# A change to a kernel

A Trainium2 kernel in raw Bass. Each change is traced through the code before it is run; then its result is given, and at the end why.

## The inputs

The reference program's inputs, by name, type and shape:

~~~text
x: float32 [8, 256, 256]
ctx_1024: float32 [8, 120, 256]
L0_ffn_w1_w: float32 [1024, 256]
L0_ffn_w1_s: float32 [1024]
L0_ffn_w2_w: float32 [1024, 256]
L0_ffn_w2_s: float32 [1024]
L0_ffn_h1_w: float32 [1024, 1024]
L0_ffn_h1_s: float32 [1024]
L0_ffn_h2_w: float32 [1024, 1024]
L0_ffn_h2_s: float32 [1024]
L0_ffn_w3_w: float32 [256, 1024]
L0_ffn_w3_s: float32 [256]
~~~

## The kernel

This version passes the check below. Parts that the changes do not touch are left out, as marked.

~~~python
import concourse.bass as bass
from concourse import mybir
from contextlib import ExitStack
NB = 8
TB = 256
D = 256
S = 120
F = 1024
NT = 4
TT = 512
NC = 2
EPS = 1e-5
NP = 7
ORDER = {0: (0, 5, 1, 2, 3, 4, 6), 1: (0, 1, 2, 3, 4, 5, 6)}
FRESH = {0: (0, 1), 1: (0, 1, 5)}
BLOCK = {0: 0, 5: 1, 6: 3}
STORED = {2: 0, 3: 1, 4: 2, 1: 3}
FILLED = {(0, 0): 0, (0, 1): 28, (0, 2): 56, (1, 0): 72, (1, 1): 100, (1, 2): 128, (2, 0): 144}
ENTRIES = {(0, 0): 0, (0, 1): 7, (0, 2): 14, (1, 0): 15, (1, 1): 22, (1, 2): 29}
RING = 8
WRING = 3
SMALL = 1.0 / 32
GUARDS = 6
TURN = ((4, 5, 6, 7, 0, 1), (6, 7, 0, 1, 4, 5))
TURN0 = (6, 7, 0, 1, 4, 5)
FIRST = (0, 1, 4, 5)
SETS = ((6, 7, 0, 1), (2, 3, 4, 5))
SPIN = (18, 1, 1, 2)
def xattn_ffn(nc, x, ctx_tok, ctx_feat, w12, h1, h2, w3, cols, s3, out):
    f32, f32r, u16, i32 = mybir.dt.float32, mybir.dt.float32r, mybir.dt.uint16, mybir.dt.int32
    bf16, f16 = mybir.dt.bfloat16, mybir.dt.float16
    ALU, ACT = mybir.AluOpType, mybir.ActivationFunctionType
    AX = mybir.AxisListType
    ctx = ExitStack()
    with ctx:
        def sb(name, shape, dt, where=ctx):
            return where.enter_context(nc.sbuf_tensor(name, shape, dt))
        def sem(name):
            return ctx.enter_context(nc.semaphore(name))
        ident = sb("ident", [128, 128], f32)
        ones = sb("ones", [128, 1], f32)
        mhalf = sb("mhalf", [128, 2], f32)
        sc = sb("sc", [128, 32], f32)
        s3b = sb("s3b", [128, D], f32)
        fl = sb("fl", [128, 22 + GUARDS], f32)
        mag = sb("mag", [128, 24], f32)
        most = sb("most", [128, 3], f32)
        ft = sb("ft", [1, 2], f32)
        spare = sb("spare", [128, 2], f32)
        pad = sb("pad", [128, 256], bf16)
        early = ExitStack()
        with early:
            gw = {n: sb(f"g_{n}", sh, f32, early) for n, sh in
                  (("w1", [128, 2, F]), ("w2", [128, 2, F]), ("h1", [128, 4, 4, 512]), ("h2", [128, 4, 4, 512]),
                   ("w3", [128, 8, D]))}
            gx = sb("gx", [128, 2, D], f32, early)
            gct = sb("gct", [S, D], f32, early)
            gcf = sb("gcf", [128, 2, S], f32, early)
            gst = sb("gst", [128, 2, 6], f32, early)
            gmv = sb("gmv", [128, 2, 2], f32, early)
# ... lines 61 to 70 left out
        xs = sb("xs", [128, 16, D], f32)
        H = [sb("H0", [128, 8, 2, TT], f32), sb("H1", [128, 8, 2, TT], f32)]
        TH = sb("TH", [128, RING, TT], f16)
        TL = sb("TL", [128, RING, TT], f32r)
        WR = [sb(f"WR{i}", [128, 4 * 512], f32r) for i in range(WRING)]
        WB = [sb(f"WB{i}", [128, 4 * 512], bf16) for i in range(WRING)]
        W12 = sb("W12", [128, 2, 2, 2, 512], f32r)
        X = sb("X", [128, 2, 2, 2, TT], f32r)
        SLY = sb("SLY", [128, 4, TT], f32)
        SL, Y = SLY[:, 0:2, :], SLY[:, 2:4, :]
        ct = sb("ct", [128, 2, 2, D], f32)
        cf = sb("cf", [128, 2, 2, 2, S], f32)
        xn = [sb(f"xn{i}", [128, 2, 2, D], f32) for i in range(2)]
        xt = sb("xt", [128, 2, 2, TB], f32)
        gl = sb("gl", [S, 2, TB], f32)
        hh = sb("hh", [S, 2, TB], f32)
        st = sb("st", [128, 2, 4, 2, 9], f32)
        mv = sb("mv", [128, 2, 4, 2, 2], f32)
        rs = sb("rs", [128, 2, 4, 2], f32)
        wS = {n: nc.dram_tensor(f"blocks_{n}", [len(STORED), 128, 4, 512], bf16, kind="Internal").ap() for n in ("h1", "h2")}
        P = [ctx.enter_context(nc.psum_tensor(f"P{i}", [128, 512], f32)) for i in range(8)]
        s_x0 = [sem("s_in0a"), sem("s_in0b")]
# ... lines 93 to 97 left out
        s_w12 = [sem(f"s_w12{i}") for i in range(2)]
        s_raw = [sem(f"s_raw{i}") for i in range(4)]
        s_comb = sem("s_comb")
        s_S = [sem(f"s_S{i}") for i in range(4)]
        s_w = [sem(f"s_w{i}") for i in range(WRING)]
        s_wb = [sem(f"s_wb{i}") for i in range(WRING)]
        s_conv, s_th = sem("s_conv"), sem("s_th")
        s_q, s_qa, s_most, s_gd = sem("s_q"), sem("s_qa"), sem("s_most"), sem("s_gd")
        s_chk = [sem(f"s_chk{i}") for i in range(4)]
        s_id, s_one, s_mh, s_eps, s_pad = sem("s_id"), sem("s_one"), sem("s_mh"), sem("s_eps"), sem("s_pad")
        s_st = [sem("s_st1"), sem("s_st2")]
        s_mv = [sem("s_mv1"), sem("s_mv2")]
        s_rs = [sem("s_rs1"), sem("s_rs2")]
        s_xn = [sem("s_xn1"), sem("s_xn2")]
        s_tr = [sem("s_tr1"), sem("s_tr2")]
        s_xt, s_gl, s_X0 = sem("s_xt"), sem("s_gl"), sem("s_X0")
        s_s, s_o = sem("s_s"), sem("s_o")
        e_mv, e_rs, e_xn, e_tr, e_xt, e_s = (sem(f"e_{n}") for n in ("mv", "rs", "xn", "tr", "xt", "s"))
        e_gl, e_h, e_o, e_x2, e_X0 = (sem(f"e_{n}") for n in ("gl", "h", "o", "x2", "X0"))
        s_h, s_x2, s_X1 = sem("s_h"), sem("s_x2"), sem("s_X1")
        s_mm1, s_sl, s_g = sem("s_mm1"), sem("s_sl"), sem("s_g")
        s_td, s_hi, s_lo, s_tf, s_pre = sem("s_td"), sem("s_hi"), sem("s_lo"), sem("s_tf"), sem("s_pre")
        s_p, s_sn, s_cd, s_ge = sem("s_p"), sem("s_sn"), sem("s_cd"), sem("s_ge")
        s_m4, s_y, s_y2, s_out = sem("s_m4"), sem("s_y"), sem("s_y2"), sem("s_out")
        s_ab, s_fl, s_fp, s_ft = sem("s_ab"), sem("s_fl"), sem("s_fp"), sem("s_ft")
        g_w, g_in, g_out = sem("g_w"), sem("g_in"), sem("g_out")
        g_st, g_mv, g_ve, g_rs, g_xn, g_tr = (sem(f"g_{n}") for n in ("st", "mv", "ve", "rs", "xn", "tr"))
        g_xt, g_s, g_gl, g_h, g_o, g_x2 = (sem(f"g_{n}") for n in ("xt", "s", "gl", "h", "o", "x2"))
        g_m, g_sl, g_A, g_B, g_C, g_m3, g_y, g_y2 = (sem(f"g_{n}") for n in ("m", "sl", "A", "B", "C", "m3", "y", "y2"))
        x_v = x.rearrange("(b p j) d -> b p j d", j=2, p=128)
        out_v = out.rearrange("(b p j) d -> b p j d", j=2, p=128)
        def side(b):
            return P[2 + b % 2]
        def piece(j):
            return P[(2, 5)[j]]
        def half_done(eng, j, early, n, late):
            if j == 0:
                eng.wait_ge(early, n)
            else:
                eng.wait_ge(late, 1)
        def gate_no(t, m, p=1):
            return 8 * p + m if t == 0 else 8 + 8 * t + m
        def bank1(t, i, p=1):
            return P[(TURN0 if (t, p) == (0, 0) else TURN[t % 2])[i % 6]]
        def tokens1(t, p):
            return slice(p * TB, (p + 1) * TB) if t == 0 else slice(0, TT)
        LOWER_FIRST = {(0, 2), (0, 4)} | {(1, p) for p in (0, 2, 4, 6)}
        def nth(L, s):
            return ORDER[L].index(s)
        def fill(c, L, s, kk):
            return FILLED[c, L] + 4 * nth(L, s) + kk
        def fill4(c, half, k):
            return FILLED[c, 2] + 8 * (1 - half) + k
        def source(c, L):
            return H[(c + L) % 2]
        def target(c, L):
            return H[(c + L + 1) % 2]
        def layer_no(c, L):
            return 2 * c + L
        def bank(c, L, s, m):
            if L == 0 and s in (0, 5):
                return P[FIRST[m]]
            return P[SETS[(s + L) % 2][m]]
        def entry(c, L, s):
            return ENTRIES[c, L] + nth(L, s)
        def product_done(eng, c, L, s, m):
            if m < 3:
                eng.wait_ge(s_p, 3 * (7 * layer_no(c, L) + nth(L, s)) + m + 1)
            else:
                eng.wait_ge(s_th if (L, s) in LOWER_FIRST else s_tf, fill(c, L, s, 3) + 1)
        def consumed(eng, t, i, p=1):
            eng.wait_ge((s_sl, s_g)[i % 2], gate_no(t, i // 2, p) + 1)
        def consumed_last(eng, t, n):
            consumed(eng, t, max(i for i in range(16) if TURN[t % 2][i % 6] == n))
        KEPT = {0: 0, 1: 4, 2: 8}
        ADDED = {(0, 0): 0, (0, 1): 8, (1, 0): 20, (1, 1): 28}
        TOTAL = {(0, 1): 0, (1, 1): 4, (0, 0): 8}
        def kept(eng, c, L, s, m):
            eng.wait_ge(s_sn, 12 * layer_no(c, L) + KEPT[s] + m + 1)
        def added(eng, c, L, blk, m):
            eng.wait_ge(s_cd, ADDED[c, L] + TOTAL[blk] + m + 1)
        MADE = 1
        def weights_in(eng, r):
            if r == MADE:
                eng.wait_ge(s_conv, 2)
            else:
                eng.wait_ge(s_w[r % WRING], 16 * (r // WRING + (0 if r % WRING == MADE else 1)))
        def upper_weights_in(eng, r):
            eng.wait_ge(s_wb[r % WRING], 16 * (r // WRING + 1))
        GELU = ({(0, 0): 0, (0, 1): 4, (1, 1): 8, (1, 0): 12}, {(0, 1): 0, (1, 1): 4, (0, 0): 8, (1, 0): 12})
        def gelu_done(eng, c, L, k, half):
            eng.wait_ge(s_ge, 16 * (2 * c + L) + GELU[L][k // 4, half] + k % 4 + 1)
        def source_ready(eng, c, L, k, half):
            if L == 0:
                eng.wait_ge(s_g, gate_no(2 * c + half, k) + 1)
            else:
                gelu_done(eng, c, 0, k, half)
        PLAIN = {0: (0, 0), 3: (1, 1), 5: (1, 0)}
        SUMS = {1: ((0, 1), (0, 0), (0, 0), 0), 2: ((1, 1), (0, 0), (0, 0), 4), 6: ((1, 0), (0, 0), (0, 0), 8),
                4: ((1, 1), (0, 1), (0, 1), 12)}
        def tile(buf, block, kk):
            return buf[:, 4 * block[0] + kk, block[1], :]
        PAIRS = ((0, 0), (0, 1), (1, 1), (1, 0))
        def raw(p):
            L, a = PAIRS[p]
            return H[L][:, 4 * a:4 * a + 4, 1, :].bitcast(bf16)
        def raw_left(eng, p):
            eng.wait_ge(s_S[p], 16)
        def operand(c, L, s, kk):
            return tile(source(c, L), PLAIN[s] if s in PLAIN else SUMS[s][2], kk)
        TESTS = 22
        BESIDE = {(0, 0, 6): (0, 1), (0, 1, 0): (2,), (0, 1, 1): (3,), (0, 1, 2): (4,), (0, 1, 3): (5,),
# ... lines 210 to 213 left out
        def beside(c, L, s):
            return BESIDE.get((c, L, s), ())
        def tested(i):
            if i < 9:
                n = 2 + i % 2
            elif i < 13:
                n = 1 - i % 2
            else:
                n = (2, 3, 0, 1)[(i - 13) % 4]
            if n >= 2:
                return (SL, Y)[n - 2].rearrange("p a t -> p (a t)")
            return (xn[0], xt)[n][:, :, :, :].rearrange("p a b d -> p (a b d)")
        def reuse_upper(eng, r):
            c, L = max(at for at, n in ENTRIES.items() if n <= r)
            if L < 2:
                eng.wait_ge(s_th, FILLED[c, L] + 4 * (r - ENTRIES[c, L]) + 4)
            else:
                eng.wait_ge(s_th, FILLED[c + 1, 0])
        def reuse(eng, r):
            c, L = max(at for at, n in ENTRIES.items() if n <= r)
            if L < 2:
                eng.wait_ge(s_tf, FILLED[c, L] + 4 * (r - ENTRIES[c, L]) + 4)
            else:
                eng.wait_ge(s_tf, FILLED[c + 1, 0])
# ... lines 238 to 240 left out
            def load_x(b):
                eng.dma_start(xs[:, 2 * b:2 * b + 2, :], x_v[b]).then_inc(s_x[b], 16)
            def load_cf(t):
                if t >= 2:
                    eng.wait_ge(s_s, 2 * (t - 1))
                eng.dma_start(cf[:, t % 2, :, :, :], ctx_feat[:, t, :, :, :]).then_inc(s_cf[t], 16)
            def load_ct(t):
                if t >= 2:
                    eng.wait_ge(s_o, 2 * (t - 1))
                eng.dma_start(ct[:, t % 2, :, :], ctx_tok[:, 2 * t:2 * t + 2, :]).then_inc(s_ct[t], 16)
            def sums_out(p):
                eng.wait_ge(s_comb, 4 * (p + 1))
                L, a = PAIRS[p]
                dst = wS[("h1", "h2")[L]][:, :, 2 * a:2 * a + 2, :].rearrange("s p k o -> p s (k o)")
                eng.dma_start(dst, raw(p)).then_inc(s_S[p], 16)
# ... lines 256 to 333 left out
        def _(eng):
            eng.memset(mhalf[:, :], -0.5).then_inc(s_mh, 1)
            eng.memset(ident[:, :], 0.0).then_inc(s_id, 1)
            eng.wait_ge(s_id, 1)
            eng.affine_select(out=ident[:, :], in_=ident[:, :], compare_op=ALU.not_equal, fill=1.0,
# ... lines 339 to 341 left out
            def rstd(norm, b):
                eng.wait_ge(s_mv[norm], b + 1)
                eng.tensor_tensor(rs[:, norm, b % 4, :], mv[:, norm, b % 4, :, 1], mhalf[:, :], ALU.pow).then_inc(s_rs[norm], 1)
            def rstd_half(norm, j):
                half_done(eng, j, e_mv, norm + 1, s_mv[norm])
                eng.tensor_tensor(rs[:, norm, 0, j:j + 1], mv[:, norm, 0, j, 1:2], mhalf[:, 0:1],
                                  ALU.pow).then_inc(e_rs if j == 0 else s_rs[norm], 1)
            def load_w12(i):
                eng.dma_start(W12[:, i, :, :, :], w12[:, i, :, :, :]).then_inc(s_w12[i], 16)
            def place(r):
                return WR[r % WRING][:, :]
            def upper_place(r):
                return WB[r % WRING][:, :]
            def load_block(r, w, blk):
                if r >= WRING:
                    reuse(eng, r - WRING)
                eng.dma_start(place(r).rearrange("p (k o) -> p k o", k=4), w[:, :, blk, :]).then_inc(s_w[r % WRING], 16)
            def load_upper_block(r, w, blk):
                if r >= WRING:
                    reuse_upper(eng, r - WRING)
                eng.dma_start(upper_place(r).rearrange("p (k o) -> p k o", k=4), w[:, :, blk, :]).then_inc(s_wb[r % WRING], 16)
            def load_w(c, L, s):
                load_upper_block(entry(c, L, s), (h1, h2)[L], BLOCK[s])
                load_block(entry(c, L, s), (h1, h2)[L], BLOCK[s])
            def load_w3(c):
                r = ENTRIES[c, 2]
                reuse_upper(eng, r - WRING)
                eng.dma_start(upper_place(r).rearrange("p (k o) -> p k o", k=8), w3).then_inc(s_wb[r % WRING], 16)
                reuse(eng, r - WRING)
                eng.dma_start(place(r).rearrange("p (k o) -> p k o", k=8), w3).then_inc(s_w[r % WRING], 16)
            def load_raw(p):
                L, a = PAIRS[p]
                for k in range(2):
                    eng.dma_start(raw(p)[:, :, k * 512:(k + 1) * 512], (h1, h2)[L][:, 2 * a + k, :, :]).then_inc(s_raw[p], 16)
            def load_sum(c, L, s):
                r = entry(c, L, s)
                if r >= WRING:
                    reuse_upper(eng, r - WRING)
                for p in range(4):
                    if PAIRS[p][0] == L:
                        eng.wait_ge(s_S[p], 16)
                eng.dma_start(upper_place(r), wS[("h1", "h2")[L]][STORED[s]].rearrange("p k o -> p (k o)")).then_inc(s_wb[r % WRING], 16)
                if r >= WRING:
                    reuse(eng, r - WRING)
                eng.dma_start(place(r), wS[("h1", "h2")[L]][STORED[s]].rearrange("p k o -> p (k o)")).then_inc(s_w[r % WRING], 16)
            rstd_half(0, 0)
            rstd_half(0, 1)
            for i in range(2):
                load_w12(i)
            rstd(0, 1)
            eng.wait_ge(s_rs[0], 2)
            eng.tensor_scalar(xn[0][:, 1, 0, :], xs[:, 2, :], mv[:, 0, 1, 0, 0:1], rs[:, 0, 1, 0:1],
                              ALU.subtract, ALU.mult).then_inc(e_xn, 1)
            rstd_half(1, 0)
            rstd_half(1, 1)
            rstd(1, 1)
            load_upper_block(0, h1, BLOCK[0])
            rstd(0, 2)
            load_upper_block(MADE, h1, BLOCK[5])
            load_block(0, h1, BLOCK[0])
            load_raw(0)
            rstd(0, 3)
# ... lines 404 to 440 left out
            with eng.If(v != 0):
                for b in range(NB):
                    for norm in range(2):
                        n = 2 * b + norm + 1
                        eng.wait_ge(g_mv, n)
                        eng.tensor_scalar(grs[:, :], gmv[:, :, 1], EPS, None, ALU.add).then_inc(g_ve, 1)
                        eng.wait_ge(g_ve, n)
                        eng.tensor_tensor(grs[:, :], grs[:, :], mhalf[:, :], ALU.pow).then_inc(g_rs, 1)
        @block.scalar
        def _(eng):
            def magnitude(i):
                eng.wait_ge(s_chk[i % 4], 16 * (i // 4 + 1))
                eng.activation(tested(i), tested(i), ACT.Abs).then_inc(s_ab, 1)
            def table(func):
                eng.activation(spare[:, :], mhalf[:, :], func)
            def copy_t(b):
                eng.wait_ge(s_tr[0], b + 1)
                if b >= 2:
                    eng.wait_ge(s_s, b - 1)
                eng.activation(xt[:, b % 2, :, :], side(b)[:, :].rearrange("p (c t) -> p c t", c=2),
                               ACT.Copy).then_inc(s_xt, 1)
            def act_s(b):
                eng.wait_ge(s_s, b + 1)
                if b >= 2:
                    eng.wait_ge(s_h, b - 1)
                eng.activation(gl[:, b % 2, :], side(b)[0:S, 0:TB], ACT.Gelu_apprx_tanh).then_inc(s_gl, 1)
            def first(b):
                t = b // 2
                eng.wait_ge(s_tr[1], b + 1)
                if t >= 2 and b % 2 == 0:
                    eng.wait_ge(s_mm1, 16 * t)
                eng.activation(X[:, t % 2, 0, :, (b % 2) * TB:(b % 2 + 1) * TB],
                               side(b)[:, :].rearrange("p (c t) -> p c t", c=2), ACT.Copy).then_inc(s_X0, 1)
            def copy_half(j):
                half_done(eng, j, e_tr, 1, s_tr[0])
                eng.activation(xt[:, 0, :, j * 128:(j + 1) * 128], piece(j)[:, 0:TB].rearrange("p (c t) -> p c t", c=2),
                               ACT.Copy).then_inc(e_xt if j == 0 else s_xt, 1)
            def act_half(j):
                half_done(eng, j, e_s, 1, s_s)
                eng.activation(gl[:, 0, j * 128:(j + 1) * 128], piece(j)[0:S, 0:128],
                               ACT.Gelu_apprx_tanh).then_inc(e_gl if j == 0 else s_gl, 1)
            def first_half(j):
                half_done(eng, j, e_tr, 2, s_tr[1])
                eng.activation(X[:, 0, 0, :, j * 128:(j + 1) * 128], piece(j)[:, 0:TB].rearrange("p (c t) -> p c t", c=2),
                               ACT.Copy).then_inc(e_X0 if j == 0 else s_X0, 1)
            def silu(t, m, p=1):
                g = gate_no(t, m, p)
                eng.wait_ge(s_mm1, 2 * g + 1)
                if g >= 2:
                    eng.wait_ge(s_g, g - 1)
                if (t, m) == (2, 0):
                    eng.wait_ge(s_fl, 9)
                at = tokens1(t, p)
                eng.activation(SL[:, g % 2, at], bank1(t, 2 * m, p)[:, at], ACT.Silu, scale=sc[:, m:m + 1]).then_inc(s_sl, 1)
            def hi(c, L, s, kk):
                f = fill(c, L, s, kk)
                if s in PLAIN:
                    source_ready(eng, c, L, 4 * PLAIN[s][0] + kk, PLAIN[s][1])
                else:
                    eng.wait_ge(s_td, 16 * layer_no(c, L) + SUMS[s][3] + kk + 1)
                if f >= RING:
                    eng.wait_ge(s_th, f - RING + 1)
                    eng.wait_ge(s_lo, f - RING + 1)
                eng.activation(TH[:, f % RING, :], operand(c, L, s, kk), ACT.Copy).then_inc(s_hi, 1)
            def hi4(c, half, k):
                f = fill4(c, half, k)
                gelu_done(eng, c, 1, k, half)
                eng.wait_ge(s_th, f - RING + 1)
                eng.wait_ge(s_lo, f - RING + 1)
                eng.activation(TH[:, f % RING, :], target(c, 1)[:, k, half, :], ACT.Copy, scale=SMALL).then_inc(s_hi, 1)
            def make_rounded(half):
                eng.wait_ge(s_wb[MADE], 16)
                at = slice(half * 1024, (half + 1) * 1024)
                eng.activation(WR[MADE][:, at], WB[MADE][:, at], ACT.Copy).then_inc(s_conv, 1)
            def snap(c, L, s, m):
                to = ({0: (1, 0), 1: (1, 1), 2: (0, 1)}, {0: (0, 0), 1: (1, 0), 2: (0, 1)})[L][s]
                product_done(eng, c, L, s, m)
                if (c, L, s) in ((0, 0, 1), (0, 0, 2)):
                    raw_left(eng, s + 1)
                eng.activation(tile(target(c, L), to, m), bank(c, L, s, m)[:, :], ACT.Copy).then_inc(s_sn, 1)
            def put_back(c, m):
                consumed_last(eng, 2 * c + 1, SETS[0][m])
                eng.activation(bank(c, 0, 2, m)[:, :], tile(target(c, 0), (1, 0), m), ACT.Copy).then_inc(s_pre, 1)
            def gelu(c, L, blk, m):
                col = 16 + 8 * L + 4 * blk[0] + m
# ... lines 526 to 601 left out
            def layer1(t):
                for m in range(8 if t == 0 else 0):
                    silu(0, m, 0)
                    if m == 4:
                        first(1)
                    if m == 6:
                        copy_t(2)
                for m in range(8):
                    silu(t, m)
                    if t == 0 and m == 5:
                        copy_t(3)
                    if t == 2 and m in (3, 4):
                        copy_t(3 + m)
                    if t % 2 == 0 and m % 2 == 1:
                        hi(t // 2, 0, 0, m // 2)
                    if t % 2 == 1 and 3 <= m <= 6:
                        hi(t // 2, 0, 1, m - 3)
                    if (t, m) in BESIDE1:
                        magnitude(BESIDE1[t, m])
            table(ACT.Gelu_apprx_tanh)
            copy_half(0)
            copy_half(1)
            act_half(0)
            act_half(1)
            copy_t(1)
            act_s(1)
            first_half(0)
            first_half(1)
            table(ACT.Silu)
            eng.wait_ge(s_sc, 16)
            layer1(0)
            early_products(0)
            layer1(1)
            late_products(0)
            for c in range(NC):
                square(c)
                gelu(c, 1, (1, 0), 0)
                gelu(c, 1, (1, 0), 1)
# ... lines 640 to 662 left out
            with eng.If(v != 0):
                for b in range(NB):
                    eng.wait_ge(g_tr, 2 * b + 1)
                    eng.activation(gxt[:, :, :], P[0][:, :].rearrange("p (c t) -> p c t", c=2), ACT.Copy).then_inc(g_xt, 1)
                    eng.wait_ge(g_s, b + 1)
                    eng.activation(ggl[:, :], P[1][0:S, 0:TB], ACT.Gelu_apprx_tanh).then_inc(g_gl, 1)
                    eng.wait_ge(g_tr, 2 * b + 2)
                    eng.activation(gX[:, :, :], P[0][:, :].rearrange("p (c t) -> p c t", c=2), ACT.Copy).then_inc(g_xt, 1)
                    for m in range(8):
                        eng.wait_ge(g_m, 24 * b + m + 1)
                        eng.activation(gSL[:, :], P[3][:, 0:TB], ACT.Silu, scale=sc[:, m:m + 1]).then_inc(g_sl, 1)
                    for n, (dst, done) in enumerate(((gB, g_B), (gA, g_C))):
                        for m in range(8):
                            eng.wait_ge(g_m, 24 * b + 8 + 8 * n + m + 1)
                            col = 16 + 8 * n + m
                            eng.activation(dst[:, m, :], P[3][:, 0:TB], ACT.Gelu, scale=sc[:, col:col + 1]).then_inc(done, 1)
        @block.vector
        def _(eng):
            def stats(norm, b):
                spread(norm, b)
                gather(norm, b)
            def spread(norm, b):
                if norm == 0:
                    eng.wait_ge(s_x[b], 16)
                for j in range(2):
                    eng.bn_stats(st[:, norm, b % 4, j, 0:6], xs[:, 2 * b + j, :]).then_inc(s_st[norm], 1)
            def gather(norm, b):
                eng.wait_ge(s_st[norm], 2 * b + 2)
                for j in range(2):
                    last = eng.bn_aggr(mv[:, norm, b % 4, j, :], st[:, norm, b % 4, j, :])
                last.then_inc(s_mv[norm], 1)
            def scale(norm, b):
                if b >= 2:
                    eng.wait_ge(s_tr[norm], b - 1)
                eng.wait_ge(s_mv[norm], b + 1)
                eng.wait_ge(s_rs[norm], b + 1)
                for j in range(1 if (norm, b) == (0, 1) else 0, 2):
                    eng.tensor_scalar(xn[norm][:, b % 2, j, :], xs[:, 2 * b + j, :], mv[:, norm, b % 4, j, 0:1],
                                      rs[:, norm, b % 4, j:j + 1], ALU.subtract, ALU.mult).then_inc(s_xn[norm], 1)
            def stats_half(j):
                eng.wait_ge(s_x0[j], 16)
                eng.bn_stats(st[:, 0, 0, j, 0:6], xs[:, j, :]).then_inc(s_st[0], 1)
                eng.wait_ge(s_st[0], j + 1)
                eng.bn_aggr(mv[:, 0, 0, j, :], st[:, 0, 0, j, :]).then_inc(e_mv if j == 0 else s_mv[0], 1)
            def spread_half(j):
                half_done(eng, j, e_x2, 1, s_x2)
                eng.bn_stats(st[:, 1, 0, j, 0:6], xs[:, j, :]).then_inc(s_st[1], 1)
            def gather_half(j):
                eng.wait_ge(s_st[1], j + 1)
                eng.bn_aggr(mv[:, 1, 0, j, :], st[:, 1, 0, j, :]).then_inc(e_mv if j == 0 else s_mv[1], 1)
            def scale_half(norm, j):
                half_done(eng, j, e_mv, norm + 1, s_mv[norm])
                half_done(eng, j, e_rs, norm + 1, s_rs[norm])
                eng.tensor_scalar(xn[norm][:, 0, j, :], xs[:, j, :], mv[:, norm, 0, j, 0:1], rs[:, norm, 0, j:j + 1],
                                  ALU.subtract, ALU.mult).then_inc(s_xn[norm], 1)
            def gate_half(j):
                half_done(eng, j, e_gl, 1, s_gl)
                at = slice(j * 128, (j + 1) * 128)
                eng.tensor_tensor(hh[:, 0, at], piece(j)[0:S, 0:128], gl[:, 0, at],
                                  ALU.mult).then_inc(e_h if j == 0 else s_h, 1)
            def add_half(j):
                half_done(eng, j, e_o, 1, s_o)
                done = e_x2 if j == 0 else s_x2
                eng.tensor_tensor(xs[:, j, :], piece(j)[:, 0:D], xs[:, j, :], ALU.add).then_inc(done, 1)
            def second_half(j):
                half_done(eng, j, e_X0, 1, s_X0)
                at = slice(j * 128, (j + 1) * 128)
                last = eng.tensor_tensor(X[:, 0, 1, :, at], piece(j)[:, 0:TB].rearrange("p (c t) -> p c t", c=2),
                                         X[:, 0, 0, :, at].bitcast(f32), ALU.subtract)
                if j == 1:
                    last.then_inc(s_X1, 1)
            def gate(b):
                eng.wait_ge(s_gl, b + 1)
                if b >= 2:
                    eng.wait_ge(s_o, b - 1)
                eng.tensor_tensor(hh[:, b % 2, :], side(b)[0:S, 0:TB], gl[:, b % 2, :], ALU.mult).then_inc(s_h, 1)
            def resid(b):
                add_in(b)
                stats(1, b)
            def add_in(b):
                eng.wait_ge(s_o, b + 1)
                r = xs[:, 2 * b:2 * b + 2, :]
                eng.tensor_tensor(r, side(b)[:, :].rearrange("p (j d) -> p j d", j=2), r, ALU.add).then_inc(s_x2, 1)
                eng.wait_ge(s_x2, b + 1)
            def second(b):
                t = b // 2
                eng.wait_ge(s_X0, b + 1)
                at = slice((b % 2) * TB, (b % 2 + 1) * TB)
                eng.tensor_tensor(X[:, t % 2, 1, :, at], side(b)[:, :].rearrange("p (c t) -> p c t", c=2),
                                  X[:, t % 2, 0, :, at].bitcast(f32), ALU.subtract).then_inc(s_X1, 1)
            def both(t, m, p=1):
                g = gate_no(t, m, p)
                eng.wait_ge(s_mm1, 2 * g + 2)
                eng.wait_ge(s_sl, g + 1)
                if t == 1 and m % 4 == 0:
                    raw_left(eng, m // 4)
                at = tokens1(t, p)
                eng.scalar_tensor_tensor(out=source(t // 2, 0)[:, m, t % 2, at], in0=bank1(t, 2 * m + 1, p)[:, at],
                                         scalar=sc[:, 8 + m:9 + m], in1=SL[:, g % 2, at],
                                         op0=ALU.mult, op1=ALU.mult).then_inc(s_g, 1)
            def add(c, L, s, kk):
                one, two, to, at = SUMS[s]
                src = source(c, L)
# ... lines 766 to 776 left out
                if s == 4:
                    eng.wait_ge(s_td, n + kk + 1)
                eng.tensor_tensor(tile(src, to, kk), tile(src, one, kk), tile(src, two, kk), ALU.subtract).then_inc(s_td, 1)
            def lo(c, L, s, kk):
                f = fill(c, L, s, kk)
                eng.wait_ge(s_hi, f + 1)
                if f >= RING:
                    eng.wait_ge(s_tf, f - RING + 1)
                eng.tensor_tensor(TL[:, f % RING, :], operand(c, L, s, kk), TH[:, f % RING, :],
                                  ALU.subtract).then_inc(s_lo, 1)
            def lo4(c, half, k):
                f = fill4(c, half, k)
                eng.wait_ge(s_hi, f + 1)
                eng.wait_ge(s_tf, f - RING + 1)
                eng.scalar_tensor_tensor(out=TL[:, f % RING, :], in0=target(c, 1)[:, k, half, :], scalar=SMALL,
                                         in1=TH[:, f % RING, :], op0=ALU.mult, op1=ALU.subtract).then_inc(s_lo, 1)
            def guard():
                eng.tensor_tensor(mag[:, 0:8], sc[:, 0:8], sc[:, 8:16], ALU.mult).then_inc(s_q, 1)
                eng.scalar_tensor_tensor(out=mag[:, 8:24], in0=sc[:, 16:32], scalar=-1.0, in1=sc[:, 16:32],
                                         op0=ALU.mult, op1=ALU.max).then_inc(s_qa, 1)
                eng.wait_ge(s_q, 1)
                eng.scalar_tensor_tensor(out=mag[:, 0:8], in0=mag[:, 0:8], scalar=-1.0, in1=mag[:, 0:8],
                                         op0=ALU.mult, op1=ALU.max).then_inc(s_qa, 1)
                eng.wait_ge(s_qa, 2)
                eng.tensor_reduce(most[:, :], mag[:, :].rearrange("p (v m) -> p v m", v=3), AX.X, ALU.max).then_inc(s_most, 1)
                eng.wait_ge(s_most, 1)
                for at, (low, high) in ((slice(0, 1), (2.0 ** -20, 2.0 ** -8)), (slice(1, 3), (2.0 ** -12, 0.06))):
                    n = TESTS + 2 * at.start
                    eng.tensor_scalar(fl[:, n:n + at.stop - at.start], most[:, at], high, None, ALU.is_gt).then_inc(s_gd, 1)
                    n = n + at.stop - at.start
                    eng.tensor_scalar(fl[:, n:n + at.stop - at.start], most[:, at], low, None, ALU.is_lt).then_inc(s_gd, 1)
            def total(c, L, blk, m):
                to = tile(target(c, L), blk, m)
                s = {(0, 1): 3, (1, 1): 4, (0, 0): 5}[blk]
                other = tile(target(c, L), (1, 0), m) if L == 1 and blk == (1, 1) else to
                product_done(eng, c, L, s, m)
                kept(eng, c, L, {(0, 1): 2, (1, 1): 1, (0, 0): 0}[blk], m)
                eng.tensor_tensor(to, bank(c, L, s, m)[:, :], other, ALU.add).then_inc(s_cd, 1)
            def test(i):
                eng.wait_ge(s_ab, i + 1)
                a = tested(i)
                eng.scalar_tensor_tensor(out=a, in0=a, scalar=1.0, in1=a, op0=ALU.is_ge, op1=ALU.not_equal,
                                         accum_out=fl[:, i:i + 1]).then_inc(s_fl, 1)
            def add_up(c, L, s):
                add(c, L, s, 0)
                add(c, L, s, 1)
                lo(c, L, s, 0)
                add(c, L, s, 2)
                lo(c, L, s, 1)
                add(c, L, s, 3)
                lo(c, L, s, 2)
                lo(c, L, s, 3)
# ... lines 829 to 908 left out
            def combine(p):
                r = raw(p)
                eng.wait_ge(s_raw[p], 32)
                eng.tensor_tensor(r[:, 3, :], r[:, 2, :], r[:, 3, :], ALU.add).then_inc(s_comb, 1)
                eng.tensor_tensor(r[:, 2, :], r[:, 0, :], r[:, 2, :], ALU.subtract).then_inc(s_comb, 1)
                eng.wait_ge(s_comb, 4 * p + 1)
                eng.tensor_tensor(r[:, 0, :], r[:, 3, :], r[:, 0, :], ALU.subtract).then_inc(s_comb, 1)
                eng.wait_ge(s_comb, 4 * p + 3)
                eng.tensor_tensor(r[:, 1, :], r[:, 1, :], r[:, 0, :], ALU.subtract).then_inc(s_comb, 1)
            def last(c, half, q):
# ... lines 919 to 930 left out
                eng.scalar_tensor_tensor(out=y, in0=p[:, :].rearrange("p (j d) -> p j d", j=2), scalar=1.0 / SMALL,
                                         in1=s3b[:, :].rearrange("p (j d) -> p j d", j=1).broadcast_to([128, 2, D]),
                                         op0=ALU.mult, op1=ALU.mult).then_inc(s_y, 1)
                eng.wait_ge(s_y, n + 1)
                r = xs[:, 4 * t + 2 * q:4 * t + 2 * q + 2, :]
                eng.tensor_tensor(r, y, r, ALU.add).then_inc(s_y2, 1)
            def final(j):
                eng.wait_ge(s_m4, 3 + j + 1)
                at = slice((j % 2) * D, (j % 2 + 1) * D)
                eng.scalar_tensor_tensor(out=Y[:, j // 2, at], in0=P[(SETS[0] + SETS[1])[2 + j]][:, 0:D], scalar=1.0 / SMALL,
                                         in1=s3b[:, :], op0=ALU.mult, op1=ALU.mult).then_inc(s_y, 1)
                eng.wait_ge(s_y, 6 + j + 1)
                eng.tensor_tensor(xs[:, 8 + j, :], Y[:, j // 2, at], xs[:, 8 + j, :], ALU.add).then_inc(s_y2, 1)
            def layer1(t):
                for m in range(8 if t == 0 else 0):
                    both(0, m, 0)
                    if m == 0:
                        stats(0, 2)
                    if m == 1:
                        scale(1, 1)
                    if m == 2:
                        scale(0, 2)
                    if m == 4:
                        second(1)
                    if m == 7:
                        stats(0, 3)
                for m in range(8):
                    both(t, m)
                    if t == 0 and m == 1:
                        scale(0, 3)
                    if t == 2 and m < 2:
                        scale(0, 6 + m)
                    if t % 2 == 1 and 2 <= m <= 5:
                        add(t // 2, 0, 1, m - 2)
                    if t % 2 == 1 and m >= 4:
                        lo(t // 2, 0, 1, m - 4)
                    if t % 2 == 0 and m in (3, 5, 7):
                        lo(t // 2, 0, 0, m // 2 - 1)
                    if (t, m) in BESIDE1:
                        test(BESIDE1[t, m])
                if t % 2 == 0:
                    lo(t // 2, 0, 0, 3)
            eng.memset(pad[:, :], 0.0).then_inc(s_pad, 1)
            eng.memset(st[:, :, :, :, 6:8], 0.0).then_inc(s_eps, 1)
            eng.memset(st[:, :, :, :, 8:9], D * EPS).then_inc(s_eps, 1)
            eng.wait_ge(s_eps, 2)
            stats_half(0)
            stats_half(1)
            scale_half(0, 0)
            scale_half(0, 1)
            spread(0, 1)
            gather(0, 1)
            gate_half(0)
            scale(0, 1)
            gate_half(1)
            add_half(0)
            spread_half(0)
            add_half(1)
            gather_half(0)
            spread_half(1)
            gather_half(1)
            scale_half(1, 0)
            scale_half(1, 1)
            gate(1)
            second_half(0)
            second_half(1)
            add_in(1)
# ... lines 998 to 1039 left out
            with eng.If(v != 0):
                for b in range(NB):
                    eng.wait_ge(g_in, 48 * (b + 1))
                    for norm in range(2):
                        n = 2 * b + norm
                        if norm:
                            eng.wait_ge(g_o, b + 1)
                            eng.tensor_tensor(gx[:, :, :], P[2][:, :].rearrange("p (j d) -> p j d", j=2), gx[:, :, :], ALU.add).then_inc(g_x2, 1)
                            eng.wait_ge(g_x2, b + 1)
                        for j in range(2):
                            eng.bn_stats(gst[:, j, :], gx[:, j, :]).then_inc(g_st, 1)
                        eng.wait_ge(g_st, 2 * n + 2)
                        for j in range(2):
# ... lines 1053 to 1072 left out
        def _(eng):
            def turn(norm, b):
                if norm == 0 and b >= 2:
                    eng.wait_ge(s_X1, b - 1)
                if norm == 0 and b in (4, 5):
                    gelu_done(eng, 0, 1, b, 0)
                for j in range(2):
                    if (norm, b, j) == (0, 1, 0):
                        eng.wait_ge(e_xn, 1)
                    else:
                        eng.wait_ge(s_xn[norm], 2 * b + j + (0 if norm == 0 and b >= 1 else 1))
                    for c in range(2):
                        out_ = eng.transpose(side(b)[:, c * TB + j * 128:c * TB + (j + 1) * 128],
                                             xn[norm][:, b % 2, j, c * 128:(c + 1) * 128], ident[:, :])
                out_.then_inc(s_tr[norm], 1)
            def score(b):
                eng.wait_ge(s_cf[b // 2], 16)
                eng.wait_ge(s_xt, b + 1)
                for c in range(2):
                    out_ = eng.matmul(side(b)[0:S, 0:TB], cf[:, (b // 2) % 2, b % 2, c, :], xt[:, b % 2, c, :],
                                      start=(c == 0), stop=(c == 1))
                out_.then_inc(s_s, 1)
            def weigh(b):
                eng.wait_ge(s_ct[b // 2], 16)
                eng.wait_ge(s_h, b + 1)
                for j in range(2):
                    out_ = eng.matmul(side(b)[:, j * D:(j + 1) * D], hh[:, b % 2, j * 128:(j + 1) * 128],
                                      ct[0:S, (b // 2) % 2, b % 2, :], start=True, stop=True)
                out_.then_inc(s_o, 1)
            def first_free(t, i, p=1):
                c = t // 2
                if i >= 6:
                    consumed(eng, t, i - 6, p)
                elif (t, p) == (0, 1):
                    consumed(eng, 0, 10 + i, 0)
                elif t % 2 == 1:
                    if i < 2:
                        consumed(eng, t - 1, 14 + i)
                    else:
                        gelu_done(eng, c, 0, i - 2, 0)
                elif t == 2:
                    if i < 2:
                        gelu_done(eng, 0, 1, 6 + i, 0)
                    else:
                        eng.wait_ge(s_y, i - 1)
            def group(t, i, p=1):
                m, v = divmod(i, 2)
                at = tokens1(t, p)
                for k in range(2):
                    for h in range(2):
                        w = W12[:, m // 4, v, k, (m % 4) * 128:(m % 4 + 1) * 128]
                        out_ = eng.matmul(bank1(t, i, p)[:, at], w, X[:, t % 2, h, k, at],
                                          start=(k == 0 and h == 0), stop=(k == 1 and h == 1))
                return out_
# ... lines 1127 to 1159 left out
                def upper(kk, m):
                    at = kk * 512 + m * 128
                    return eng.matmul(bank(c, L, s, m)[:, :], WB[r % WRING][:, at:at + 128], TH[:, fill(c, L, s, kk) % RING, :],
                                      start=(not lower_first and s in FRESH[L] and kk == 0),
                                      stop=(lower_first and kk == 3), skip_group_check=True)
                def lower(kk, m):
                    at = kk * 512 + m * 128
                    return eng.matmul(bank(c, L, s, m)[:, :], WR[r % WRING][:, at:at + 128], TL[:, fill(c, L, s, kk) % RING, :],
                                      start=(lower_first and s in FRESH[L] and kk == 0),
                                      stop=(not lower_first and kk == 3), skip_group_check=True)
# ... lines 1170 to 1213 left out
            def out_bank(c, half, j):
                if (c, half) == (1, 0):
                    return P[(SETS[0] + SETS[1])[2 + j]][:, 0:D]
                return P[SETS[0][2 * (1 - half) + j // 2]][:, (j % 2) * D:(j % 2 + 1) * D]
# ... lines 1218 to 1248 left out
            def spin(n):
                for _ in range(n):
                    eng.matmul(P[0][:, 0:256], pad[:, 0:128], pad[:, :], start=True, stop=True)
            def attend(t, i):
                if (t, i) == (0, 2):
                    score(2)
                if (t, i) == (0, 8):
                    turn(0, 3)
                if (t, i) == (0, 14):
                    score(3)
                if t == 2 and i in (6, 8):
                    turn(0, 3 + i // 2)
                if t == 2 and i in (12, 14):
                    score(i // 2)
# ... lines 1263 to 1274 left out
                    turn(1, 5)
            def layer1(t):
                if t == 0:
                    eng.wait_ge(s_X1, 1)
                    for i in range(16):
                        if i % 8 == 0:
                            eng.wait_ge(s_w12[i // 8], 16)
                        if i >= 6:
                            consumed(eng, 0, i - 6, 0)
                        group(0, i, 0).then_inc(s_mm1, 1)
                        if i == 9:
                            turn(1, 1)
                        if i == 12:
                            turn(0, 2)
                eng.wait_ge(s_X1, 2 * t + 2)
                for i in range(16):
                    first_free(t, i)
                    group(t, i).then_inc(s_mm1, 1)
                    attend(t, i)
            def turn_half(norm, j):
                eng.wait_ge(s_xn[norm], j + 1)
                for c in range(2):
                    out_ = eng.transpose(piece(j)[:, c * 128:(c + 1) * 128], xn[norm][:, 0, j, c * 128:(c + 1) * 128], ident[:, :])
                out_.then_inc(e_tr if j == 0 else s_tr[norm], 1)
            def score_half(j):
                eng.wait_ge(e_cf, 16)
                half_done(eng, j, e_xt, 1, s_xt)
                for c in range(2):
                    out_ = eng.matmul(piece(j)[0:S, 0:128], cf[:, 0, 0, c, :], xt[:, 0, c, j * 128:(j + 1) * 128],
                                      start=(c == 0), stop=(c == 1))
                out_.then_inc(e_s if j == 0 else s_s, 1)
            def weigh_half(j):
                eng.wait_ge(e_ct, 16)
                half_done(eng, j, e_h, 1, s_h)
                eng.matmul(piece(j)[:, 0:D], hh[:, 0, j * 128:(j + 1) * 128], ct[0:S, 0, 0, :],
                           start=True, stop=True).then_inc(e_o if j == 0 else s_o, 1)
            eng.wait_ge(s_pad, 1)
            spin(SPIN[0])
            eng.wait_ge(s_id, 2)
            turn_half(0, 0)
            turn_half(0, 1)
            score_half(0)
            score_half(1)
            spin(SPIN[1])
            weigh_half(0)
            spin(SPIN[2])
            weigh_half(1)
            spin(SPIN[3])
            turn(0, 1)
# ... lines 1324 to 1327 left out
            for c in range(NC):
# ... lines 1329 to 1336 left out
                for half in (1, 0):
                    if (c, half) == (1, 0):
# ... lines 1339 to 1344 left out
                        eng.wait_ge(s_gd, 4)
                        eng.matmul(P[SETS[1][3]][0:1, 0:TESTS + GUARDS], ones[:, :], fl[:, :], start=True, stop=True).then_inc(s_fp, 1)
                        for j in range(4):
                            for k in range(4, 8):
# ... lines 1349 to 1366 left out
                    def turned(norm):
                        for j in range(2):
                            eng.wait_ge(g_xn, 4 * b + 2 * norm + j + 1)
                            for c in range(2):
                                out_ = eng.transpose(P[0][:, c * TB + j * 128:c * TB + (j + 1) * 128],
                                                     gxn[:, j, c * 128:(c + 1) * 128], ident[:, :])
                        out_.then_inc(g_tr, 1)
# ... lines 1374 to 1408 left out
_INS = ["x", "ctx_tok", "ctx_feat", "w12", "h1", "h2", "w3", "cols", "s3"]
def kernel(x, ctx_1024, L0_ffn_w1_w, L0_ffn_w1_s, L0_ffn_w2_w, L0_ffn_w2_s, L0_ffn_h1_w, L0_ffn_h1_s,
# ... lines 1411 to 1414 left out
    def by_input(w):
        w = np.asarray(w)
        return w.T.reshape(-1, 128, w.shape[0]).transpose(1, 0, 2)
    def by_block(w):
        w = np.asarray(w).T.reshape(2, 4, 128, 2, 512)
        return w.transpose(2, 1, 3, 0, 4).reshape(128, 4, 4, 512)
# ... lines 1421 to 1434 left out
    for name in _INS:
        a = np.ascontiguousarray(arrays[name])
        given[f"in_{name}"] = a
        args.append(nc.dram_tensor(f"in_{name}", a.shape, mybir.dt.from_np(a.dtype), kind="ExternalInput").ap())
    args.append(nc.dram_tensor("out", (NB * TB, D), mybir.dt.float32, kind="ExternalOutput").ap())
# ... lines 1440 to 1443 left out
~~~

## The check

Each version is built for the chip and then run in the instruction-level simulator with its race detector on. The run must end, and the outputs must be finite and agree with the reference within bounds. A version can fail by a data race, a semaphore race, a deadlock, NaN or inf, wrong values, a read of memory that it has not written, or a refusal by the build. The simulator fills memory that was never written with NaN and refuses most reads of bytes that still belong to an earlier tile.

## Change 1, to the kernel above

~~~diff
--- before.py
+++ after.py
@@ -48,6 +48,7 @@
         ft = sb("ft", [1, 2], f32)
         spare = sb("spare", [128, 2], f32)
         pad = sb("pad", [128, 256], bf16)
+        nm = sb("nm", [128, 1], f32)
         early = ExitStack()
         with early:
             gw = {n: sb(f"g_{n}", sh, f32, early) for n, sh in
@@ -104,6 +105,7 @@
         s_conv, s_th = sem("s_conv"), sem("s_th")
         s_q, s_qa, s_most, s_gd = sem("s_q"), sem("s_qa"), sem("s_most"), sem("s_gd")
         s_chk = [sem(f"s_chk{i}") for i in range(4)]
+        s_nm = sem("s_nm")
         s_id, s_one, s_mh, s_eps, s_pad = sem("s_id"), sem("s_one"), sem("s_mh"), sem("s_eps"), sem("s_pad")
         s_st = [sem("s_st1"), sem("s_st2")]
         s_mv = [sem("s_mv1"), sem("s_mv2")]
@@ -130,6 +132,8 @@
             return P[2 + b % 2]
         def piece(j):
             return P[(2, 5)[j]]
+        def carried(j):
+            return P[(1, 4)[j]][:, 0:D]
         def half_done(eng, j, early, n, late):
             if j == 0:
                 eng.wait_ge(early, n)
@@ -390,8 +394,9 @@
                 load_w12(i)
             rstd(0, 1)
             eng.wait_ge(s_rs[0], 2)
-            eng.tensor_scalar(xn[0][:, 1, 0, :], xs[:, 2, :], mv[:, 0, 1, 0, 0:1], rs[:, 0, 1, 0:1],
-                              ALU.subtract, ALU.mult).then_inc(e_xn, 1)
+            eng.wait_ge(s_nm, 1)
+            eng.tensor_scalar(xn[0][:, 1, 0, :], xs[:, 2, :], nm[:, 0:1], rs[:, 0, 1, 0:1],
+                              ALU.add, ALU.mult).then_inc(e_xn, 1)
             rstd_half(1, 0)
             rstd_half(1, 1)
             rstd(1, 1)
@@ -479,6 +484,9 @@
                 half_done(eng, j, e_s, 1, s_s)
                 eng.activation(gl[:, 0, j * 128:(j + 1) * 128], piece(j)[0:S, 0:128],
                                ACT.Gelu_apprx_tanh).then_inc(e_gl if j == 0 else s_gl, 1)
+            def keep_half(j):
+                eng.wait_ge(s_xn[1], j + 1)
+                eng.activation(xs[:, j, :], carried(j), ACT.Copy).then_inc(e_x2 if j == 0 else s_x2, 1)
             def first_half(j):
                 half_done(eng, j, e_tr, 2, s_tr[1])
                 eng.activation(X[:, 0, 0, :, j * 128:(j + 1) * 128], piece(j)[:, 0:TB].rearrange("p (c t) -> p c t", c=2),
@@ -624,9 +632,11 @@
             act_half(0)
             act_half(1)
             copy_t(1)
+            keep_half(0)
             act_s(1)
             first_half(0)
             first_half(1)
+            keep_half(1)
             table(ACT.Silu)
             eng.wait_ge(s_sc, 16)
             layer1(0)
@@ -705,25 +715,21 @@
                 eng.wait_ge(s_st[0], j + 1)
                 eng.bn_aggr(mv[:, 0, 0, j, :], st[:, 0, 0, j, :]).then_inc(e_mv if j == 0 else s_mv[0], 1)
             def spread_half(j):
-                half_done(eng, j, e_x2, 1, s_x2)
-                eng.bn_stats(st[:, 1, 0, j, 0:6], xs[:, j, :]).then_inc(s_st[1], 1)
+                half_done(eng, j, e_o, 1, s_o)
+                eng.bn_stats(st[:, 1, 0, j, 0:6], carried(j)).then_inc(s_st[1], 1)
             def gather_half(j):
                 eng.wait_ge(s_st[1], j + 1)
                 eng.bn_aggr(mv[:, 1, 0, j, :], st[:, 1, 0, j, :]).then_inc(e_mv if j == 0 else s_mv[1], 1)
             def scale_half(norm, j):
                 half_done(eng, j, e_mv, norm + 1, s_mv[norm])
                 half_done(eng, j, e_rs, norm + 1, s_rs[norm])
-                eng.tensor_scalar(xn[norm][:, 0, j, :], xs[:, j, :], mv[:, norm, 0, j, 0:1], rs[:, norm, 0, j:j + 1],
+                eng.tensor_scalar(xn[norm][:, 0, j, :], carried(j) if norm else xs[:, j, :], mv[:, norm, 0, j, 0:1], rs[:, norm, 0, j:j + 1],
                                   ALU.subtract, ALU.mult).then_inc(s_xn[norm], 1)
             def gate_half(j):
                 half_done(eng, j, e_gl, 1, s_gl)
                 at = slice(j * 128, (j + 1) * 128)
                 eng.tensor_tensor(hh[:, 0, at], piece(j)[0:S, 0:128], gl[:, 0, at],
                                   ALU.mult).then_inc(e_h if j == 0 else s_h, 1)
-            def add_half(j):
-                half_done(eng, j, e_o, 1, s_o)
-                done = e_x2 if j == 0 else s_x2
-                eng.tensor_tensor(xs[:, j, :], piece(j)[:, 0:D], xs[:, j, :], ALU.add).then_inc(done, 1)
             def second_half(j):
                 half_done(eng, j, e_X0, 1, s_X0)
                 at = slice(j * 128, (j + 1) * 128)
@@ -980,12 +986,12 @@
             scale_half(0, 1)
             spread(0, 1)
             gather(0, 1)
+            eng.wait_ge(s_mv[0], 2)
+            eng.tensor_scalar(nm[:, 0:1], mv[:, 0, 1, 0, 0:1], -1.0, None, ALU.mult).then_inc(s_nm, 1)
             gate_half(0)
             scale(0, 1)
             gate_half(1)
-            add_half(0)
             spread_half(0)
-            add_half(1)
             gather_half(0)
             spread_half(1)
             gather_half(1)
@@ -1281,6 +1287,10 @@
                             eng.wait_ge(s_w12[i // 8], 16)
                         if i >= 6:
                             consumed(eng, 0, i - 6, 0)
+                        if i == 3:
+                            eng.wait_ge(e_x2, 1)
+                        if i == 4:
+                            eng.wait_ge(s_x2, 1)
                         group(0, i, 0).then_inc(s_mm1, 1)
                         if i == 9:
                             turn(1, 1)
@@ -1291,6 +1301,9 @@
                     first_free(t, i)
                     group(t, i).then_inc(s_mm1, 1)
                     attend(t, i)
+            def carry_half(j):
+                eng.wait_ge(s_x0[j], 16)
+                eng.matmul(carried(j), ident[:, :], xs[:, j, :], start=True, stop=False)
             def turn_half(norm, j):
                 eng.wait_ge(s_xn[norm], j + 1)
                 for c in range(2):
@@ -1306,11 +1319,13 @@
             def weigh_half(j):
                 eng.wait_ge(e_ct, 16)
                 half_done(eng, j, e_h, 1, s_h)
-                eng.matmul(piece(j)[:, 0:D], hh[:, 0, j * 128:(j + 1) * 128], ct[0:S, 0, 0, :],
-                           start=True, stop=True).then_inc(e_o if j == 0 else s_o, 1)
+                eng.matmul(carried(j), hh[:, 0, j * 128:(j + 1) * 128], ct[0:S, 0, 0, :],
+                           start=False, stop=True).then_inc(e_o if j == 0 else s_o, 1)
             eng.wait_ge(s_pad, 1)
             spin(SPIN[0])
             eng.wait_ge(s_id, 2)
+            carry_half(0)
+            carry_half(1)
             turn_half(0, 0)
             turn_half(0, 1)
             score_half(0)
~~~

### Trace

1. The diff, hunk by hunk.
- Adds SBUF `nm` [128, 1] f32.
- Adds semaphore `s_nm`.
- Adds `carried(j)`: P1 for j=0 and P4 for j=1, columns 0:256.
- The GpSimd scaling of `xn[0][:, 1, 0, :]` now waits for `s_nm` and adds `nm` instead of subtracting the mean.
- Adds `keep_half(j)` on ScalarE. It waits for `s_xn[1]`, copies `carried(j)` into `xs[:, j, :]` and increments `e_x2` or `s_x2`.
- Places `keep_half(0)` after `copy_t(1)` and `keep_half(1)` after `first_half(1)`.
- `spread_half` and `scale_half(1, j)` read `carried(j)`; `add_half` is removed.
- VectorE writes `nm` after `gather(0, 1)`.
- PE waits for `e_x2` at i=3 and `s_x2` at i=4 of the first pass.
- Adds `carry_half(j)`; `weigh_half` now accumulates in `carried(j)`.

2. `nm`. Does the wait before it name the right write? `s_mv[0]` gets 1 from `stats_half(1)`, whose j=1 branch increments it, and 2 from `gather(0, 1)`, whose last `bn_aggr` carries the increment. The waited column is `mv[:, 0, 1, 0, 0:1]`, the j=0 aggregate, while the increment sits on j=1. Both are VectorE instructions, and the Trainium skill's PSUM page calls that queue strict FIFO. A same-engine read straight behind a write is the hazard in the vector page's DRAIN warning. Here another VectorE instruction and a semaphore wait lie between them. The value is -mean and the new op is (x + nm) * rs, the same arithmetic. `nm` is in SBUF, so GpSimd may read it. It is written once, before `s_nm` reaches 1. Closed by `eng.wait_ge(s_nm, 1)`.

3. Carry matmul. `eng.matmul(carried(j), ident[:, :], xs[:, j, :], start=True, stop=False)` has K=128, M=128, N=256, which is 1 KiB of one bank. Both inputs are f32 SBUF. `ident` is covered by `s_id` at 2 and `xs` by `s_x0[j]` at 16. The result is xs[:, j, :], since ident transposed is the identity.

4. Are the bits and the partial sum in P1 and P4 left alone until `weigh_half`? PE issues `turn_half(0, j)` and `score_half(j)` into P2 and P5, and `spin` into `P[0][:, 0:256]`. None has P1 or P4. `weigh_half(j)` then adds with `start=False` over the same 256 columns and all 128 partitions, so every addressed bit was set by the carry. The sum equals the former `add_half` result. Closed.

5. VectorE reads of `carried(j)`. `spread_half(0)` waits for `e_o` at 1 and `spread_half(1)` for `s_o` at 1, both from `weigh_half`. `scale_half(1, j)` is behind them, with waits for the mean and for rs. Could PE write P4 while VectorE reads P1? Those are different banks. The ScalarE read in `keep_half(j)` starts after `s_xn[1]` reaches j+1, so VectorE's last read of that bank has completed and the two engines do not meet there.

6. Overwrite of `xs[:, j, :]` by `keep_half(j)`. Earlier readers are `stats_half(j)`, `scale_half(0, j)` and the carry matmul. The carry precedes `weigh_half(j)` on PE, and matmuls complete in program order. The chain is `e_o`/`s_o`, `spread_half`, `scale_half(1, j)`, `s_xn[1]`. `scale_half(0, j)` is in the chain through `s_xn[0]`, the transpose, score and gate. Closed.

7. Reuse of P2 and P5. `turn_half(1, j)` writes `piece(j)` after `s_xn[1]` reaches j+1. The last VectorE reader is `gate_half(j)`, whose increment `weigh_half(j)` waited for. The last ScalarE reader, `act_half(j)`, precedes that gate. Closed.

8. Deadlock? ScalarE waits in `keep_half(0)` for `scale_half(1, 0)`, with `act_s(1)` behind it. VectorE reaches `scale_half(1, 0)` through `gate_half`, `scale(0, 1)`, `spread_half` and `gather_half`. Those need `act_half`, `copy_half`, the two `weigh_half` calls and GpSimd's `rstd` calls. GpSimd needs `s_nm`, which VectorE issues before `gate_half(0)`. `act_s(1)` serves `gate(1)`, which stands after `scale_half(1, 1)`. No cycle appears in the printed lines.

9. First pass of layer 1. `TURN0 = (6, 7, 0, 1, 4, 5)` puts i=3 in P1 and i=4 in P4. i=3 waits for `e_x2` at 1. The only printed increment of `e_x2` is `keep_half(0)`, so P1 is safe. i=4 waits for `s_x2` at 1, intended to be `keep_half(1)`.

10. Who else increments `s_x2`? `add_in(b)` ends in `.then_inc(s_x2, 1)` followed by `eng.wait_ge(s_x2, b + 1)`. Before the change, `add_half(1)` and `add_in(1)` both ran on VectorE, so the values 1 and 2 came in program order. Now 1 should come from ScalarE and 2 from VectorE. Is `keep_half(1)` ordered before `add_in(1)`?
- ScalarE order: `first_half(0)`, `first_half(1)`, `keep_half(1)`.
- VectorE order: `gate(1)`, `second_half(0)`, `second_half(1)`, `add_in(1)`.
- `second_half(1)` waits for `s_X0` at 1, which `first_half(1)` raises, one instruction before `keep_half(1)`.
- `add_in(1)` waits for `s_o` at 2, from `weigh(1)` on PE.

None of these waits follows `keep_half(1)`. Once `first_half(1)` completes, the two increments are free to come in either order.

11. Could a PE dependency order `weigh(1)` after `keep_half(1)`? `weigh(1)` needs `s_h` at 2, from `gate(1)`, which needs `act_s(1)`. That stands before `first_half(0)` on ScalarE. The PE lines after `turn(0, 1)` are left out, but PE's printed waits for the keeps stand only inside `layer1(0)`. `eng.wait_ge(s_X1, 1)` at its top needs `second_half(1)`, again not `keep_half(1)`. The first `consumed` wait, which would imply a `silu` behind `keep_half(1)`, comes at i=6, too late for i=4.

12. Consequence. With `add_in(1)` finishing first, `s_x2` is 1 and PE passes i=4. It then writes P4 with `start=True` while `keep_half(1)` may still read P4 into `xs[:, 1, :]`. That is a bank conflict and a lost residual, but it follows from the ambiguous semaphore. VectorE's own wait for 2 needs both increments and stays sound.

13. Remaining places. `s_xn[1]` is still raised by VectorE alone. `nm` adds 4 bytes of payload per partition. No new engine/memory pairing is illegal: ScalarE and VectorE read PSUM, and GpSimd touches only SBUF.

14. Weighing. The values, the accumulation and the `xs` overwrite hold up. The one fault is `s_x2`: its wait for 1 can be met by an increment from either of two engines that nothing printed orders. The lack of order is present on every schedule, while the P4 conflict happens only if `add_in(1)` wins and PE arrives early. The forecast is that the race detector reports a semaphore race on `s_x2`, with the data race on P4 as the less likely first report.

Verdict before the run: it fails with a semaphore race (chance of passing: 7 in 100).

### Result

The version failed with a semaphore race.

~~~text
SemaphoreRace: DVE (I-2036) increments semaphore 182:s_x2 from 1 to 2 and is not ordered after PE (I-3714)'s wait for it >= 1, which can be met by Activation (I-512) (incremented it to 1) and also by this update: on hardware the wait may pass after either.
~~~

## Trying a fix

Step 10 found this fault: PE I-3714 is the i=4 wait for `s_x2` at 1, Activation I-512 is `keep_half(1)`, DVE I-2036 is `add_in(1)`. VectorE must wait for the keep's increment before adding; `add_in` suffices, and every count stays.

~~~diff
--- before.py
+++ after.py
@@ -747,4 +747,6 @@
                 stats(1, b)
             def add_in(b):
+                if b == 1:
+                    eng.wait_ge(s_x2, 1)
                 eng.wait_ge(s_o, b + 1)
                 r = xs[:, 2 * b:2 * b + 2, :]
~~~

VectorE's increment to 2 now follows a wait that only `keep_half(1)` can meet, so it is ordered after the increment that PE counts. The later `add_in` calls follow in VectorE order. No cycle appears: the keep needs `scale_half(1, 1)` and `first_half(1)`, and `second_half(1)`, before `add_in(1)`, already needs the latter. The counts and memory are unchanged. A hidden fault in P1 or P4 from a left-out line remains the main risk. Chance of passing: 88 in 100.

The patched version passed the check.

The pass bears out the added wait: `add_in(1)` now follows `keep_half(1)`, so only the keep can meet PE's wait for 1. This cures the fault and keeps the change; the patched version was not run on a chip. "VectorE must wait" is too strong: a PE wait for `s_x2` at 1 before `weigh(1)` would give the same order, provided that it stands after `turn_half(1, 1)` on PE, which `keep_half(1)` needs through `first_half(1)`; the PE lines that would show this are left out. VectorE gives up overlapping `add_in(1)` with `keep_half(1)`. No other printed place shows the slip.

## Why change 1 failed

By the rule for a wait for at least a count, an increment that it did not count, but by which it can also be met, must be ordered after the wait or after the increments that it counted; otherwise it races.

In the passing kernel `add_half(1)`, `spread_half(1)` and `add_in(1)` stood on VectorE in queue order, so both increments and the printed waits for 1 and 2 were ordered.

A chip can be harmed (not run). If `add_in(1)` wins, group 4 may write P4 with `start=True` while ScalarE still reads it. The Trainium skill's PSUM page says such a collision raises an error and mostly returns wrong data to the reader.

The trace in hindsight. Steps 10 and 11 decided it and hold: step 10 found the two incrementers without an order, and step 11 ruled out an indirect order through PE. Step 11 had to leave the PE lines after `turn(0, 1)` open; the failing run shows that they supply no such order. The P4 conflict of step 12 was not what the run reported; it is closed in the patched version, because PE's wait for 1 now implies `keep_half(1)`. The pass also raised no objection to the `nm` path, the accumulation or the freedom from deadlock in steps 2, 4 and 8.

To carry over. When a change moves an increment of a counted semaphore to another engine or adds a wait on that semaphore, list every increment and check, for each wait, that each increment the wait does not count is ordered after that wait or after the increments it counts.
